# A change to a kernel

A Trainium2 kernel in raw Bass. Each change is traced through the code before it is run; then its result is given, and at the end why.

## The inputs

From the reference program:

~~~python
kernel_name = 'mk_gnn_preln_d2_gnn_r8_f81a59'
~~~

The reference program's inputs, by name, type and shape:

~~~text
x: float32 [6250, 256]
src: int32 [100000]
dst: int32 [100000]
edge_attr_256: float32 [100000, 256]
L0_gnn_u: float32 [64, 256]
L0_gnn_Wq: float32 [256, 256]
L0_gnn_bq: float32 [256]
L0_gnn_Wk: float32 [256, 256]
L0_gnn_bk: float32 [256]
L0_gnn_Wv: float32 [256, 256]
L0_gnn_bv: float32 [256]
L0_gnn_Wo: float32 [256, 256]
L0_gnn_bo: float32 [256]
L0_gnn_W1: float32 [256, 768]
L0_gnn_b1: float32 [256]
L0_gnn_W2: float32 [256, 256]
L0_gnn_b2: float32 [256]
L1_gnn_W1: float32 [256, 256]
L1_gnn_b1: float32 [256]
L1_gnn_Wn: float32 [512, 256]
L1_gnn_bn: float32 [256]
L1_gnn_w_param: float32 [256]
L1_gnn_b_param: float32 [256]
~~~

## The kernel

This version passes the check below. Parts that the changes do not touch are left out, as marked.

~~~python
import itertools
from contextlib import ExitStack
import concourse.bass as bass
from concourse import mybir
F32, F16 = mybir.dt.float32, mybir.dt.float16
I32, I16 = mybir.dt.int32, mybir.dt.int16
ALU = mybir.AluOpType
ACT = mybir.ActivationFunctionType
AX = mybir.AxisListType.X
P = 128
N, E, D = 6250, 100000, 256
HEADS = 8
DH = D // HEADS
KD = D // P
# ... lines 15 to 18 left out
SW = 128
NWS = -(-N // SW)
GROUPS = 5
SPREAD = 1
G1 = GROUPS - SPREAD
SORTS = G1 + GROUPS
EG = E // GROUPS
KP = 125
COLS = EG // KP
# ... lines 28 to 37 left out
SLOTS, TB = 5, 4
BEATS = -(-TILES // TB)
OHS = 12
# ... lines 41 to 55 stand in the diff
TURN_ATOM = FINAL_ATOM + 5
BIAS_ATOM = FINAL_ATOM + 9
ATOMS = FINAL_ATOM + 13
# ... lines 59 to 67 left out
EBLK = EB * P
EBLKS = -(-SPREAD * EG // EBLK)
# ... lines 70 to 82 left out
FIRST = 13
WBLOCK = 6
# ... lines 85 to 89 left out
VECS = ["bq", "bk", "bv", "bo", "b1", "lb1", "wp", "bp"]
class Chain:
    def __init__(self, eng, sem, base=0):
        self.eng, self.sem, self.base, self.n = eng, sem, base, 0
# ... lines 94 to 96 left out
    def sync(self):
        self.eng.wait_ge(self.sem, self.base + self.n)
    def do(self, ins):
        self.mark(ins)
        self.sync()
def gnn_program(nc, a, out):
    ctx = ExitStack()
    with ctx:
        def sb(name, shape, dt=F32):
            return ctx.enter_context(nc.sbuf_tensor(name, shape, dt))
        def sem(name):
            return ctx.enter_context(nc.semaphore(name))
        y0_dram = nc.dram_tensor("y0_scratch", (NW, P, CH), F32).ap()
# ... lines 110 to 115 stand in the diff
        store = sb("store", [P, (NW + 2 * CHB) * CH])
        oh = sb("oh", [P, CHB * CH])
        dist = sb("dist", [P, 2 * CH])
        msk = sb("msk", [P, NWS * COLS], F16)
        cum = sb("cum", [P, NWS * COLS], F16)
        hits = sb("hits", [P, BATCH * P], F16)
        win = sb("win", [P, SORTS * COLS], F16)
        v1 = sb("v1", [P, SORTS * COLS], F16)
        v2 = sb("v2", [P, SORTS * COLS], F16)
# ... lines 125 to 139 left out
        w1bT = sb("w1bT", [P, KD * D])
        w2T = sb("w2T", [P, KD * D])
# ... lines 142 to 145 left out
        ident = sb("ident", [P, P])
        tri = sb("tri", [P, P])
        ones = sb("ones", [P, P])
        zr = sb("zr", [P, BOTH], F16)
# ... lines 150 to 162 stand in the diff
        wexp = sb("wexp", [P, KD])
        rwexp = sb("rwexp", [P, KD])
        kv = sb("kv", [P, 2, KD])
        maskh = sb("maskh", [P, KD, HEADS])
        k8 = sb("k8", [P, KD, HEADS])
        v8 = sb("v8", [P, KD, HEADS])
        qk = sb("qk", [P, KD, HEADS])
        y9 = sb("y9", [P, KD, HEADS + 1])
        m9 = sb("m9", [HEADS + 1, D])
# ... lines 172 to 180 left out
        bank = [ctx.enter_context(nc.psum_tensor(f"bank{i}", [P, 512], F32)) for i in range(8)]
        pt, pS, pR, pA, pB = bank[0:4], bank[4], bank[5], bank[6], bank[7]
# ... lines 183 to 191 left out
        after = RING * D + BATCH * TILES
# ... lines 193 to 204 left out
        w1_raw, wo_raw, w2_raw = raw([P, 2, 3 * D]), raw([P, 2, D]), raw([P, 2, D])
# ... lines 206 to 208 left out
        vrow = raw([P, P])[0:2 * len(VECS), :]
        keys = msk[:, 0:4 * GROUPS * COLS].bitcast(I32)
# ... lines 211 to 216 stand in the diff
        zeros = pre[:, 0:10 * D]
        at = [0]
# ... lines 219 to 230 left out
        fold = [t[:, 2 * CH * c:2 * CH * (c + 1)].bitcast(F32) for t in (msk, cum) for c in range(FSLOTS // 2)]
        w1aT, w1cT, woT = slot2k(oh, 0), slot2k(oh, 1), slot2k(oh, 2)
# ... lines 233 to 237 left out
        def vec(name, k):
            c = 2 * VECS.index(name) + k
# ... lines 240 to 249 stand in the diff
        s_g = [sem(f"s_rows{b}") for b in range(SLOTS)]
        s_abs, s_oh, s_mm, s_acc = (sem(n) for n in ("s_abs", "s_oh", "s_mm", "s_acc"))
# ... lines 252 to 277 left out
        s_fl = [sem(f"s_y0load{i}") for i in range(CBODIES)]
        s_fs = sem("s_resultstore")
# ... lines 280 to 295 stand in the diff
        WORK = list(itertools.accumulate((job_weight(a) for a in range(ATOMS)), initial=0.0))
        def spread_over(budgets):
# ... lines 298 to 302 left out
        BLOCKS = spread_over([1.0] * (WBLOCK + 1) + [2.0] * (FIRST - WBLOCK - 1) + [0.76] * (EBLKS - 2 - FIRST)) + [range(0)] * 2
# ... lines 304 to 351 left out
        K = slice(0, KP)
        @block.sync
        def _(sp):
            whole = (EBLKS - 1) * EBLK
            sp.dma_start(raw_src[0:EBLKS - 1, :], a["src"][0:whole].rearrange("(r f) -> r f", r=EBLKS - 1)).then_inc(s_src, 16)
            sp.dma_start(raw_src[EBLKS - 1:EBLKS, 0:ELAST * EB], a["src"][whole:SPREAD * EG].unsqueeze(0)).then_inc(s_src, 16)
# ... lines 358 to 364 left out
            for n, key in enumerate(("src", "dst")):
                sp.dma_start(keys[0:KP, n * GROUPS * COLS:(n + 1) * GROUPS * COLS].rearrange("p (g f) -> p g f", g=GROUPS),
                             a[key].rearrange("(g p f) -> p g f", g=GROUPS, p=KP)).then_inc(s_keys, 16)
            for b in range(1, ESLOTS):
                edge_load(b)
            for n, name in enumerate(VECS):
                sp.dma_start(vrow[2 * n:2 * n + 2, :], a[name].rearrange("(k p) -> k p", k=2)).then_inc(s_vec, 16)
# ... lines 372 to 387 left out
            def x_norm(n):
                if n < CHB:
                    sp.wait_ge(s_bn0, NW)
# ... lines 391 to 400 stand in the diff
                if b + ESLOTS < EBLKS:
                    edge_load(b + ESLOTS)
# ... lines 403 to 405 left out
                elif chunk_of(b) is not None and chunk_of(b) + CHB < NW:
# ... lines 407 to 411 left out
            sp.wait_ge(s_z, 1)
            for r in range(COPIES):
# ... lines 414 to 419 stand in the diff
            def x_chunk(n):
                q = n % CHB
# ... lines 422 to 436 left out
            for n in range(NW + 3):
                if n < NW:
                    y0_store(n)
                if 1 <= n <= NW:
# ... lines 441 to 446 stand in the diff
                if n < LASTS:
                    sp.wait_ge(s_fy, n + 1)
# ... lines 449 to 466 left out
        def _(gp):
            gp.memset(zeros, 0.0).then_inc(s_zt, 1)
            gp.iota(rows0[0:KP, :], pattern=[[0, G1], [1, COLS]], base=0, channel_multiplier=COLS).then_inc(s_gi, 1)
            gp.iota(dec_a[:, :], pattern=[[1, 2 * P]], base=0, channel_multiplier=0).then_inc(s_gi, 1)
            gp.iota(dec_b[:, 0:2], pattern=[[P, 2]], base=0, channel_multiplier=1).then_inc(s_gi, 1)
            gp.memset(ones[:, :], 1.0).then_inc(s_gi, 1)
            gp.memset(zr[:, :], 0.0).then_inc(s_gi, 1)
            gp.wait_ge(s_gi, 5)
            gp.affine_select(out=tri[:, :], in_=ones[:, :], compare_op=ALU.is_gt, fill=0.0, base=0,
# ... lines 476 to 481 stand in the diff
                    gp.wait_ge(s_ix, b + 1)
                if j % 2 == 0:
                    gp.wait_ge(s_mg, t // 2 + 1)
                if nth_on_copy(t) == 0:
                    gp.wait_ge(s_zf[r], 16)
                else:
                    gp.wait_ge(s_sa[r], 16 * nth_on_copy(t))
                gp.indirect_dma_start(out=aggc_dram[r][:, :], out_offset=bass.IndirectOffsetOnAxis(ap=idx1[:, b, j:j + 1], axis=0),
                                      in_=merged[:, t // 2 % MSLOTS, (t % 2) * D:(t % 2 + 1) * D], in_offset=None,
                                      compute_op=ALU.add).then_inc(s_sa[r], 16)
            for r in range(COPIES):
                gp.wait_ge(s_sa[r], 16 * sum(copy_of(t) == r for t in range(ETILES)))
            gp.sem_inc(s_z, 1)
            gp.wait_ge(s_a1, 2 + NW)
            gp.wait_ge(s_ps, 16 * NW)
            def fold_piece(to, by, n):
                into, off = (aggc_dram[r].rearrange("(p c) f -> p (c f)", p=P)[:, n * PIECE:(n + 1) * PIECE] for r in (to, by))
                gp.dma_start(into, off, accum_op=ALU.add).then_inc(s_fa, 16)
            def gathers(table_dram, g):
                gp.wait_ge(s_dec, g + 1)
                stage = 0 if g < G1 else 1
                for t in range(TILES):
# ... lines 504 to 510 left out
                    if done:
                        gp.wait_ge(s_mm, done)
# ... lines 513 to 516 left out
                    if t % 8 == 7 and g < 2 and n < PIECES:
                        if g and n == 0:
                            gp.wait_ge(s_fa, 16 * PIECES)
# ... lines 520 to 522 left out
            def clear(n):
                gp.wait_ge(s_ys[n % CHB], 16 * (n // CHB) + 16)
                gp.memset(agg[:, n * CH:(n + 1) * CH], 0.0).then_inc(s_z2, 1)
            for n in range(NW):
                gp.wait_ge(s_h2, n + 1)
                at = agg[:, n * CH:(n + 1) * CH]
                gp.tensor_tensor(at, at, slot2k(ring, n % CHB), ALU.add).then_inc(s_y0, 1)
# ... lines 530 to 533 left out
            for q in range(CHB):
                gp.wait_ge(s_gs[q], 16 * CBODIES)
            gp.wait_ge(s_hs, 16 * NW)
            for g in range(G1, SORTS):
                gathers(g_dram[:, :], g)
            for n in range(LASTS):
                if n % CHB == 0:
                    gp.wait_ge(s_fl[n // CHB], 16 * CHB)
                    gp.wait_ge(s_nr, n // CHB + 1)
# ... lines 543 to 546 left out
                gp.wait_ge(s_o, n + 1)
                at = pre[:, n * CH:(n + 1) * CH]
                gp.tensor_tensor(at, at, agg[:, n * CH:(n + 1) * CH], ALU.add).then_inc(s_fy, 1)
        @block.scalar
        def _(act):
            act.wait_ge(s_zt, 1)
            for r in range(2):
                act.dma_start(aggc_dram[r].rearrange("(p c e) f -> p c (e f)", p=P, c=5),
                              zeros.unsqueeze(1).to_broadcast([P, 5, 10 * D])).then_inc(s_zf[r], 16)
# ... lines 556 to 558 left out
            act.dma_start(w1_raw, a["w1"].rearrange("(k p) f -> p k f", p=P)).then_inc(s_w, 16)
            act.dma_start(wo_raw, a["wo"].rearrange("(k p) f -> p k f", p=P)).then_inc(s_w, 16)
            act.dma_start(w2_raw, a["w2"].rearrange("(k p) f -> p k f", p=P)).then_inc(s_w, 16)
            act.dma_start(wq_raw, a["wq"].rearrange("(k p) f -> p k f", p=P)).then_inc(s_w, 16)
            for r in range(2, COPIES):
# ... lines 564 to 573 stand in the diff
                xq = slot2k(ring, n % CHB)
                for j in range(2):
                    k = n * 2 + j
# ... lines 577 to 579 left out
            def h_out(n):
                act.wait_ge(s_tp, n + CHB + 1)
                act.copy(slot2k(ring, CHB + n % 2), pt[0][:, :]).then_inc(s_hT, 1)
            def weights_out(n):
                act.wait_ge(s_wtr, n + 1)
                act.copy(w9[0:HEADS, n % 2, :], pt[0][0:HEADS, 0:WIN]).then_inc(s_w9, 1)
# ... lines 586 to 600 left out
            for b in range(EBLKS):
                n, last = chunk_of(b), after_chunk(b)
                if b == WBLOCK:
                    weights_ready()
                if b == FIRST - 1:
# ... lines 606 to 612 stand in the diff
                    act.activation(soft[:, 1, last % 2, :], soft[:, 0, last % 2, :], ACT.Exp).then_inc(s_e, 1)
                if n is not None:
                    h_out(n)
# ... lines 616 to 657 left out
            act.wait_ge(s_rank, G1 + 1)
# ... lines 659 to 732 left out
        def _(dve):
            def ts(o, i, a1, a2, o0, o1=None):
                return dve.tensor_scalar(o, i, a1, a2, o0, o1) if o1 is not None else dve.tensor_scalar(o, i, a1, a2, o0)
# ... lines 736 to 742 left out
            dve.wait_ge(s_gi, CONSTS)
# ... lines 744 to 755 left out
            dve.sem_inc(s_rows, 1)
            dve.wait_ge(s_srct, 1)
            pc.do(dve.tensor_copy(scol[:, :, :], pS[:, 0:ETILES].rearrange("p (j b) -> p j b", j=EB)))
            pc.mark(ts(dcol[:, :, :], scol[:, :, :], trash[:, :], None, ALU.subtract))
            pc.do(ts(key16[:, :, :], scol[:, :, :], float(KEY0), None, ALU.add))
            pc.do(dve.tensor_copy(skey[:, :, :], key16.bitcast(F16)[:, :, :]))
            dve.sem_inc(s_scol, 1)
            dve.wait_ge(s_keys, 32)
            pc.do(ts(part_a[K, :], sort_keys[K, :], 7, None, ALU.logical_shift_right))
            pc.do(dve.tensor_copy(win[K, :], part_a[K, :]))
            pc.do(ts(v2i[K, :], sort_keys[K, :], float(KEY0), None, ALU.add))
            half = G1 * COLS
# ... lines 768 to 776 stand in the diff
                        pc.mark(dve.tensor_tensor(dot[:, k, :], w[:, k, :], u_bc, ALU.mult))
                    pc.sync()
                    pc.do(dve.tensor_reduce(kv[:, n, :], dot, AX, ALU.add))
                    c = 2 * VECS.index(bias)
                    pc.do(dve.tensor_tensor(kv[:, n, :], kv[:, n, :], vcol[:, c:c + 2], ALU.add))
# ... lines 782 to 802 stand in the diff
                me, mo, qe, qo = (st[:, :, c] for c in (1, 4, 2, 5))
                pc.mark(dve.tensor_tensor(mean[:, :], me, mo, ALU.add))
                pc.mark(dve.tensor_tensor(var[:, :], me, mo, ALU.subtract))
                pc.mark(dve.tensor_tensor(nmr[:, :], qe, qo, ALU.add))
                pc.sync()
                pc.mark(dve.tensor_tensor(var[:, :], var[:, :], var[:, :], ALU.mult))
                pc.mark(ts(mean[:, :], mean[:, :], 0.5, None, ALU.mult))
                pc.mark(ts(nmr[:, :], nmr[:, :], 1.0 / D, EPS, ALU.mult, ALU.add))
                pc.sync()
                pc.do(dve.scalar_tensor_tensor(out=var[:, :], in0=var[:, :], scalar=0.25, in1=nmr[:, :],
                                               op0=ALU.mult, op1=ALU.add))
                dve.sem_inc(s_var, 1)
                dve.wait_ge(s_sq, which)
                pc.do(dve.reciprocal(rstd[:, :], rstd[:, :]))
                pc.do(dve.scalar_tensor_tensor(out=nmr[:, :], in0=mean[:, :], scalar=-1.0, in1=rstd[:, :],
# ... lines 818 to 853 stand in the diff
                    do(dve.tensor_tensor(cmpw[:, :, 0:NWS], iotac[:, :].unsqueeze(2).to_broadcast([P, 2, NWS]),
                                         firstj[:, :].unsqueeze(1).to_broadcast([P, 2, NWS]), ALU.is_ge))
                elif n == PLACE_ATOM + 7:
# ... lines 857 to 867 stand in the diff
                elif n == SPLIT_ATOM:
                    do(ts(dec_c[K, :], place[K, :], 7, None, ALU.logical_shift_right))
                    do(ts(place[K, :], place[K, :], P - 1, None, ALU.bitwise_and))
                elif n == SPLIT_ATOM + 1:
                    do(dve.tensor_copy(rtab[K, :], place[K, :]))
                    do(dve.tensor_copy(ttab[K, :], dec_c[K, :]))
                elif n == SPLIT_ATOM + 2:
                    pass
                elif n == SPLIT_ATOM + 3:
                    dve.sem_inc(s_rank, 1)
            first = Chain(dve, s_sort)
            def column_atom(sig, n):
# ... lines 880 to 893 left out
                elif op == 1:
                    if at:
                        dve.wait_ge(s_col, at)
                    dve.tensor_tensor(grid(hits[K, :], P), numbers(P), pairs(rtab, 0)(P), ALU.is_equal).then_inc(s_hit, 1)
# ... lines 898 to 903 left out
            def final_atom(sig, n):
                w128 = pR[:, 128:128 + JT]
                if n == 0:
                    dve.wait_ge(s_offr, sig + 1)
                    dve.scalar_tensor_tensor(out=jobtile, in0=w128, scalar=-1.0 / SW, in1=dec_a[:, 0:JT],
                                             op0=ALU.mult, op1=ALU.add).then_inc(s_lag, 1)
                    ts(off_all[:, sig % 2 * JW:sig % 2 * JW + JT], pR[0:1, 128:128 + JT], float(D // SW), None, ALU.mult)
                elif n == 1:
# ... lines 912 to 915 left out
                    ts(lagr[:, :], jobtile[0:1, :], float(sig * TILES), None, ALU.add).then_inc(s_lag, 1)
                elif n == 2:
                    dve.wait_ge(s_lag, 4 * sig + 2)
                    ts(lagr[:, :], lagr[:, :], RING - 1, None, ALU.bitwise_and).then_inc(s_lag, 1)
                elif n == 3:
                    dve.wait_ge(s_scat, sig + 1)
                    dve.tensor_copy(code[:, :], pS[:, 0:TILES]).then_inc(s_code, 1)
                    dve.tensor_copy(node16, pS[:, NLOC:NLOC + TILES]).then_inc(s_code, 1)
                    dve.wait_ge(s_lag, 4 * sig + 3)
                    ts(slot_all[:, sig % 2 * JW:sig % 2 * JW + JT], lagr[:, :], 8, None, ALU.logical_shift_left).then_inc(s_lag, 1)
                elif n == 4:
                    dve.wait_ge(s_code, 2 * sig + 1)
                    base = (SPREAD + sig) * EG if sig < G1 else 0
                    ts(idx_all[:, sig % 2 * TILES:(sig % 2 + 1) * TILES], codei[:, :], float(base - KEY0), float(base),
                       ALU.add, ALU.max).then_inc(s_dec, 1)
                    dve.wait_ge(s_code, 2 * sig + 2)
                    ts(nodes, node16i, float(KEY0), None, ALU.subtract).then_inc(s_node, 1)
                elif n == BIAS_ATOM - FINAL_ATOM - 1:
                    dve.wait_ge(s_turn, sig + 1)
                    dve.tensor_copy(turned[:, 0, :], pS[:, TURN:TURN + P])
                    dve.tensor_copy(turned[0:TREST, 1, :], pR[0:TREST, TURN:TURN + P]).then_inc(s_node, 1)
                elif n == ATOMS - FINAL_ATOM - 1:
# ... lines 938 to 940 left out
                    dve.sem_inc(s_off, 1)
# ... lines 942 to 949 left out
            def add_job(g, p):
# ... lines 951 to 964 left out
                dve.tensor_tensor(to, pt[n % TB][:, 0:D], to, ALU.add).wait_op(s_mm, n + 1, "sem-ge").then_inc(s_acc, 1)
# ... lines 966 to 987 left out
            def first_rows(b):
                dve.wait_ge(s_same, b + 1)
                dve.scalar_tensor_tensor(out=firsts[:, :, b], in0=seen[:, :, b], scalar=1.5, in1=dcol[:, :, b],
                                         op0=ALU.is_lt, op1=ALU.mult).then_inc(s_first, 1)
            def targets(b):
                dve.wait_ge(s_first, b + 1)
                ts(idx1[:, b, :], firsts[:, :, b], trash[:, :], None, ALU.add).then_inc(s_ix, 1)
# ... lines 995 to 999 left out
            def scores(n):
                dve.wait_ge(s_sc, n + 1)
                sc, d = soft[:, 2, n % 2, :].rearrange("p (j h) -> p j h", j=2), soft[:, 0, n % 2, :]
                dve.scalar_tensor_tensor(out=sc, in0=pt[0][:, 0:2 * HEADS].rearrange("p (j h) -> p j h", j=2),
                                         scalar=float(DH) ** -0.5, in1=sbias[:, :, :], op0=ALU.mult, op1=ALU.add).then_inc(s_scv, 1)
                dve.wait_ge(s_scv, n + 2)
                dve.tensor_tensor(d, soft[:, 2, n % 2, :], soft[:, 2, n % 2, :], ALU.subtract).then_inc(s_d, 1)
            def weights(n):
# ... lines 1008 to 1010 left out
                dve.tensor_tensor(soft[:, 1, n % 2, :], soft[:, 1, n % 2, :], soft[:, 2, n % 2, :], ALU.mult).then_inc(s_wg, 1)
# ... lines 1012 to 1040 left out
            def fold_in(n):
                dve.wait_ge(s_fc[n % FSLOTS], loads_before(n % FSLOTS) + 16 * (n // FSLOTS + 1))
                at = agg[:, n * CH:(n + 1) * CH]
                dve.tensor_tensor(at, fold[n % FSLOTS], at, ALU.add).then_inc(s_fi, 1)
            def add_sums(n):
# ... lines 1046 to 1048 left out
                dve.tensor_tensor(pc_, pt[n % 2][:, :], pc_, ALU.add).then_inc(s_t1, 1)
# ... lines 1050 to 1053 left out
            for n in range(NW):
# ... lines 1055 to 1062 left out
                dve.tensor_tensor(x2, x2, b2bc[:, :].unsqueeze(1).to_broadcast([P, 2, D]), ALU.add).then_inc(s_xb, 1)
                dve.wait_ge(s_xb, n + 1)
                dve.wait_ge(s_p2, n + 1)
                dve.tensor_tensor(agg[:, n * CH:(n + 1) * CH], pt[2 + n % 2][:, :], xq, ALU.add).then_inc(s_x1, 1)
# ... lines 1067 to 1072 left out
            def h2_out(n):
                dve.wait_ge(s_t2, n + 1)
                dve.tensor_copy(slot2k(oh, n % CHB), pt[n % 2][:, :]).then_inc(s_h2T, 1)
# ... lines 1076 to 1098 left out
            def ratio(n):
# ... lines 1100 to 1102 left out
                ts(slot2k(ring, q), sums_at[q][:, :], 1e-6, 0.9999999, ALU.max, ALU.min).then_inc(s_v4, 1)
            def unsigmoid(n):
                q = n % CHB
                dve.wait_ge(s_lnd, n + 1)
                dve.tensor_tensor(slot2k(ring, q), slot2k(ring, q), slot2k(oh, q), ALU.subtract).then_inc(s_dif, 1)
# ... lines 1108 to 1112 left out
            def bundle(n):
                dve.wait_ge(s_bm, n + CHB + 1)
                bc = bnbc[:, :].unsqueeze(1).to_broadcast([P, 2, D])
                dve.tensor_tensor(agg[:, n * CH:(n + 1) * CH].rearrange("p (j f) -> p j f", j=2),
                                  pt[n % CHB % 2][:, :].rearrange("p (j f) -> p j f", j=2), bc, ALU.add).then_inc(s_bd, 1)
            def scale(n):
# ... lines 1119 to 1123 left out
                ts(rtop[:, at], tops[:, at], 1e-30, None, ALU.max).then_inc(s_top, 1)
                dve.wait_ge(s_top, 2 * n + 2)
                dve.reciprocal(rtop[:, at], rtop[:, at]).then_inc(s_tr, 1)
            def norm_in(i):
                dve.wait_ge(s_sqd, CHB * (i + 1))
                at = slice(i * 2 * CHB, (i + 1) * 2 * CHB)
                ts(var[:, at], ss[:, at], 2.0 ** -100, None, ALU.max).then_inc(s_nv, 1)
            def norm_out(i):
# ... lines 1132 to 1138 left out
                dve.tensor_tensor(rstd[:, at], var[:, at], nmr[:, at], ALU.mult).then_inc(s_nr, 1)
# ... lines 1140 to 1157 left out
            for n in range(LASTS, NW):
                dve.wait_ge(s_o2, n - LASTS + 1)
                at = pre[:, n * CH:(n + 1) * CH]
                dve.tensor_tensor(at, at, agg[:, n * CH:(n + 1) * CH], ALU.add).then_inc(s_fy2, 1)
        @block.tensor
        def _(pe):
            for s, n in ((s_tp, CHB), (s_scv, 1), (s_a1, 2),
                         (s_pv, 2), (s_bm, CHB), (s_bd, 2)):
                pe.sem_inc(s, n)
            def mm(o, l, r, start, stop, skip=False):
                return pe.matmul(o, l, r, start=start, stop=stop, skip_group_check=skip)
            pe.wait_ge(s_gi, CONSTS)
            pe.wait_ge(s_rows, 1)
            for j in range(EB):
                r = pe.transpose(pS[:, j * EBLKS:(j + 1) * EBLKS],
# ... lines 1173 to 1212 stand in the diff
            def job_windows(alone):
                for j in range(2):
                    width = min(P, JT - j * P)
                    r = mm(pR[:, 128 + j * P:128 + j * P + width], w2c[:, j:j + 1].to_broadcast([P, P]), ident[:, 0:width],
                           alone, alone or j == 1, not alone)
                return r
            def turn_nodes(sig):
                pe.wait_ge(s_node, 2 * sig + 1)
                pe.transpose(pS[:, TURN:TURN + P], nodes[:, 0:P], ident[:, :])
                pe.transpose(pR[0:TREST, TURN:TURN + P], nodes[:, P:TILES], ident[:, :]).then_inc(s_turn, 1)
            def job_biases(sig):
                pe.wait_ge(s_pick, sig + 1)
                pe.wait_ge(s_node, 2 * sig + 2)
                mm(pR[:, 128:128 + JT], turned[:, 0, :], pick[:, 0, :], True, False, True)
# ... lines 1227 to 1232 stand in the diff
            def close_slots():
                mm(pS[:, 0:BOTH], zr[:, 0:P], zr[:, :], False, True, True).then_inc(s_scat, 1)
            def columns(sig, batch):
# ... lines 1236 to 1240 left out
                for a in range(BATCH // 2):
                    for i in range(2):
                        mm(pS[:, 0:TILES], column(ohr[K, b, 0, :], a, i), column(tmov[K, b, :], a, i), False, False, True)
# ... lines 1244 to 1252 stand in the diff
                if n >= 0 and n % COLUMN_OPS == COLUMN_OPS - 1 and n // COLUMN_OPS < BATCHES:
                    columns(sig, n // COLUMN_OPS)
# ... lines 1255 to 1258 left out
                elif a == BIAS_ATOM:
# ... lines 1260 to 1319 left out
            for b in range(EBLKS):
                n = chunk_of(b)
                atoms = BLOCKS[b]
                half = len(atoms) // 2
                if b == WBLOCK:
# ... lines 1325 to 1331 stand in the diff
                    weight_transpose(n - 1)
                elif n is None and chunk_of(b - CSTEP) == NW - 1:
                    weight_transpose(NW - 1)
                for k in atoms[:half]:
                    sort_atom(0, k)
                if b + 1 < EBLKS:
# ... lines 1338 to 1458 left out
            def bundle_product(n):
# ... lines 1460 to 1463 left out
                for j in range(2):
                    for k in range(2 * KD):
                        src = slot2k(ring, CHB + q) if k < KD else slot2k(ring, q)
# ... lines 1467 to 1493 left out
~~~

## The check

Each version is built for the chip and then run in the instruction-level simulator with its race detector on. The run must end, and the outputs must be finite and agree with the reference within bounds. A version can fail by a data race, a semaphore race, a deadlock, NaN or inf, wrong values, a read of memory that it has not written, or a refusal by the build. The simulator fills memory that was never written with NaN and refuses most reads of bytes that still belong to an earlier tile. The race detector takes semaphore waits and drains, with what follows from them, as order. Queue order serves between TensorE's matmuls and transposes, except in the row-tile case below; on another engine it does not order a compute instruction's write after an earlier compute instruction's read, whatever the distance. It also counts as data races, when nothing orders them, two engines on one PSUM bank and 32-partition quadrant, reads included; two matmuls from different row tiles of one tiling mode into one bank and quadrant; and two Pool instructions in which different Q7 cores both read or both write the same 16 partitions, the cores being counted from each operand's start partition. A wait on an engine's compute instruction covers its earlier compute instructions. Most reads of SBUF or PSUM bytes last written under another tensor's name are refused, padding included.

## Change 1, to the kernel above

~~~diff
--- before.py
+++ after.py
@@ -41,15 +41,16 @@
 QUAD = 4
 SEGS = 7
 WSEG = NWS // SEGS
-SLOTW = 2
 BATCH = 4
 BATCHES = COLS // BATCH
 COLUMN_OPS = 4
-SCAN_ATOM = SEGS
-COUNT_ATOM = SCAN_ATOM + -(-NWS // SLOTW)
-PLACE_ATOM = COUNT_ATOM + 2
-SLOT_ATOM = PLACE_ATOM + 9
-TREE_ATOM = SLOT_ATOM + -(-NWS // SLOTW)
+COUNT_ATOM = SEGS
+CC_ATOM = COUNT_ATOM + 3
+PLACE_ATOM = CC_ATOM + 5
+PRE_ATOM = PLACE_ATOM + 13
+PW = 3
+PRES = -(-NWS // PW)
+TREE_ATOM = PRE_ATOM + PRES
 SPLIT_ATOM = TREE_ATOM + 8
 RANK_ATOMS = SPLIT_ATOM + 4
 FINAL_ATOM = RANK_ATOMS + BATCHES * COLUMN_OPS + 5
@@ -110,6 +111,7 @@
         aggc_dram = [nc.dram_tensor(f"agg_copy{r}", (AROWS, D), F32).ap() for r in range(COPIES)]
         pre_dram = nc.dram_tensor("pre_scratch", (NW, P, CH), F32).ap()
         ht_dram = nc.dram_tensor("ht_scratch", (NW, P, CH), F32).ap()
+        brow_dram = nc.dram_tensor("column_starts", (2, NWS * COLS), F16).ap()
         g_dram = nc.dram_tensor("g_table", (NBLK * P, D), F32).ap()
         g_chunks = g_dram.rearrange("(c j p) f -> c p j f", p=P, j=2)
         agg = sb("agg", [P, NW * CH])
@@ -150,13 +152,14 @@
         iota1 = sb("iota1", [P, SW])
         iota2 = sb("iota2", [P, JT, 2], F16)
         iotac = sb("iotac", [P, 2])
-        cnt = sb("cnt", [P, NWS])
+        tri16 = sb("tri16", [P, P], F16)
+        pick16 = sb("pick16", [P, 2 * NWS - 1], F16)
+        startc = sb("startc", [P, 1])
         toti = sb("toti", [P, NWS], I32)
         totf = sb("totf", [P, NWS])
         endr = sb("endr", [P, NWS])
         startr = sb("startr", [P, NWS])
         firstj = sb("firstj", [P, NWS])
-        adj = sb("adj", [P, NWS])
         cmpw = sb("cmpw", [P, 2, NWS + 1])
         w2c = sb("w2c", [P, 2])
         vcol = sb("vcol", [P, 2 * len(VECS)])
@@ -211,6 +214,10 @@
         sort_keys = keys[:, SPREAD * COLS:2 * GROUPS * COLS]
         rows0 = msk[:, 4 * GROUPS * COLS:4 * GROUPS * COLS + 2 * G1 * COLS].bitcast(I32)
         part_a = cum[:, 0:2 * SORTS * COLS].bitcast(I32)
+        cumf = cum[:, :].bitcast(F32)
+        colcnt, colend, colstart = (cumf[0:NWS, n * COLS:(n + 1) * COLS] for n in range(3))
+        diag = cumf[0:NWS, 3 * COLS:3 * COLS + NWS]
+        brow = cum[0:NWS, 8 * COLS:10 * COLS]
         v2i = v2[:, :].bitcast(I16)
         v1i = v1[:, :].bitcast(I16)
         codei = code[:, :].bitcast(I16)
@@ -240,10 +247,14 @@
             return vcol[:, c:c + 1]
         s_keys, s_w, s_w3, s_vec = (sem(n) for n in ("s_keys", "s_w", "s_w3", "s_vec"))
         s_gi, s_p = sem("s_gpconst"), sem("s_vprologue")
-        s_vt, s_vc, s_wt, s_wtc, s_we = sem("s_vt"), sem("s_vc"), sem("s_wt"), sem("s_wtc"), sem("s_we")
-        s_k8, s_qk, s_qkc, s_y, s_yc, s_m, s_mc = (sem(n) for n in
-                                                    ("s_k8", "s_qk", "s_qkc", "s_y", "s_yc", "s_m", "s_mc"))
+        s_wt, s_wtc, s_we = sem("s_wt"), sem("s_wtc"), sem("s_we")
+        s_attv, s_attp = sem("s_attention_vector"), sem("s_attention_tensor")
+        VC, K8, QKC, YC, MC = range(1, 6)
+        VT, QK, Y, M = range(1, 5)
         s_sort, s_cnt, s_pre, s_w2, s_offr = (sem(n) for n in ("s_sort", "s_cnt", "s_pre", "s_w2", "s_offr"))
+        s_mask, s_cc, s_start, s_startd, s_startl = (sem(n) for n in
+                                                     ("s_mask", "s_colcount", "s_colstart", "s_startstore", "s_startload"))
+        s_pf, s_pfd = sem("s_prefix"), sem("s_placed")
         s_col, s_colmm, s_scat, s_dec = (sem(n) for n in ("s_col", "s_colmm", "s_scat", "s_dec"))
         s_hit, s_code, s_lag = sem("s_hit"), sem("s_code"), sem("s_lag")
         s_node, s_pick, s_turn, s_nl = (sem(n) for n in ("s_node", "s_pick", "s_turn", "s_jobbias"))
@@ -280,16 +291,14 @@
         s_o, s_fy, s_bn0, s_v4 = (sem(n) for n in ("s_o", "s_fy", "s_bn0", "s_v4"))
         s_o2, s_fy2 = sem("s_relu2"), sem("s_result2")
         s_top, s_tr = sem("s_top"), sem("s_rowscale")
-        CONSTS = 7
+        CONSTS = 10
         def job_weight(a):
-            if a < SCAN_ATOM:
-                return 0.75
             if a < COUNT_ATOM:
-                return 0.8
-            if SLOT_ATOM <= a < TREE_ATOM:
-                return 0.75
+                return 1.4
+            if PRE_ATOM <= a < TREE_ATOM:
+                return 0.65
             if a < RANK_ATOMS:
-                return 0.6 if TREE_ATOM <= a < SPLIT_ATOM else 0.25
+                return 0.6 if TREE_ATOM <= a < SPLIT_ATOM else 0.35
             if a < FINAL_ATOM - 5:
                 return 0.42
             return 0.3
@@ -391,10 +400,19 @@
                 else:
                     sp.wait_ge(s_tp, n - CHB + 1 + CHB)
                 x_rows(n)
+            def column_starts(sig):
+                sp.wait_ge(s_start, sig + 1)
+                sp.dma_start(brow_dram.rearrange("r (w c) -> w r c", w=NWS),
+                             brow.rearrange("w (r c) -> w r c", r=2)).then_inc(s_startd, 16)
+                sp.wait_ge(s_startd, 16 * (sig + 1))
+                sp.dma_start(msk[KP:KP + 2, :], brow_dram[:, :]).then_inc(s_startl, 16)
+            starts_block = next(b for b in range(EBLKS) if PLACE_ATOM + 3 in BLOCKS[b])
             def pre_store(n):
                 sp.wait_ge(s_pv, 2 + n + 1)
                 sp.dma_start(pre_dram[n], pre[:, n * CH:(n + 1) * CH]).then_inc(s_ps, 16)
             for b in range(EBLKS):
+                if b == starts_block:
+                    column_starts(0)
                 for n in (2 * b + CHB, 2 * b + CHB + 1):
                     if n < NW:
                         x_stat(n)
@@ -414,6 +432,8 @@
                 for n in range(sum(FILLS[:r]), sum(FILLS[:r + 1])):
                     sp.dma_start(agg[:, n * CH:(n + 1) * CH].rearrange("p (j f) -> p j f", j=2),
                                  aggc_dram[0].rearrange("(c j p) f -> c p j f", p=P, j=2)[n]).then_inc(s_zf[r], 16)
+            for sig in range(1, G1 + 1):
+                column_starts(sig)
             sp.wait_ge(s_a1, 2 + NW)
             sp.wait_ge(s_mm, JOBS1)
             sp.wait_ge(s_ps, 16 * NW)
@@ -441,6 +461,8 @@
                     ht_store(n - 1)
                 if n >= 3:
                     g_store(n - 3)
+            for sig in range(G1 + 1, SORTS):
+                column_starts(sig)
             sp.wait_ge(s_mm, len(ORDER))
             sp.wait_ge(s_hs, 16 * NW)
             def result(n):
@@ -476,6 +498,11 @@
                              pattern=[[1, P]], channel_multiplier=-1).then_inc(s_gi, 1)
             gp.affine_select(out=ident[:, :], in_=ones[:, :], compare_op=ALU.is_equal, fill=0.0, base=0,
                              pattern=[[1, P]], channel_multiplier=-1).then_inc(s_gi, 1)
+            gp.memset(pick16[:, :], 0.0).then_inc(s_gi, 1)
+            gp.wait_ge(s_gi, 8)
+            gp.memset(pick16[:, NWS - 1:NWS], 1.0).then_inc(s_gi, 1)
+            gp.affine_select(out=tri16[:, :], in_=tri[:, :], compare_op=ALU.is_gt, fill=1.0, base=KP,
+                             pattern=[[0, P]], channel_multiplier=-1).then_inc(s_gi, 1)
             for t in range(ETILES):
                 b, j, r = t // EB, t % EB, copy_of(t)
                 if j == 0:
@@ -564,10 +591,10 @@
                 act.dma_start(aggc_dram[r].rearrange("(p c e) f -> p c (e f)", p=P, c=5),
                               zeros.unsqueeze(1).to_broadcast([P, 5, 10 * D])).then_inc(s_zf[r], 16)
             def weights_ready():
-                for n, (dst, src) in enumerate(((w1aT, pt[0]), (w1bT, pt[2]), (w1cT, pt[3]), (w2T, pS), (woT, pt[0]))):
+                for n, (dst, src) in enumerate(((w1aT, pt[0]), (w1bT, pt[2]), (w1cT, pt[3]), (w2T, pt[2]), (woT, pt[0]))):
                     act.wait_ge(s_wt, n + 1)
                     act.copy(dst[:, 0:CH] if n in (0, 2, 4) else dst[:, :], src[:, :]).then_inc(s_wtc, 1)
-                act.wait_ge(s_vc, 1)
+                act.wait_ge(s_attv, VC)
                 act.activation(wexp[:, :], vcol[:, 2 * VECS.index("wp"):2 * VECS.index("wp") + 2], ACT.Exp).then_inc(s_we, 1)
             def norm_relu(n):
                 act.wait_ge(s_xl[n % CHB], XLOADS + 16 * (n // CHB) + 16)
@@ -606,7 +633,7 @@
                     act.wait_ge(s_var, 1)
                     act.activation(rstd[:, :], var[:, :], ACT.Sqrt).then_inc(s_sq, 1)
                     act.wait_ge(s_ln, 1)
-                    act.wait_ge(s_qkc, 1)
+                    act.wait_ge(s_attv, QKC)
                     norm_relu(0)
                 if last is not None:
                     act.wait_ge(s_d, last + 1)
@@ -768,9 +795,9 @@
             pc.mark(ts(v1i[K, 0:half], rows0[K, :], float(KEY0), None, ALU.add))
             pc.do(ts(v1i[K, half:], keys[K, 0:GROUPS * COLS], float(KEY0), None, ALU.add))
             def weights_ready():
-                dve.wait_ge(s_vt, 1)
-                dve.tensor_copy(vcol[:, :], pR[:, 0:2 * len(VECS)]).then_inc(s_vc, 1)
-                dve.wait_ge(s_vc, 1)
+                dve.wait_ge(s_attp, VT)
+                dve.tensor_copy(vcol[:, :], pR[:, 0:2 * len(VECS)]).then_inc(s_attv, 1)
+                dve.wait_ge(s_attv, VC)
                 dve.wait_ge(s_w, 16 * 7)
                 for n, (w, bias, dst) in enumerate(((wk_raw, "bk", k8), (wv_raw, "bv", v8))):
                     for k in range(KD):
@@ -782,21 +809,21 @@
                     for k in range(KD):
                         pc.mark(ts(dst[:, k, :], maskh[:, k, :], kv[:, n, k:k + 1], None, ALU.mult))
                     pc.sync()
-                dve.sem_inc(s_k8, 1)
-                dve.wait_ge(s_qk, 1)
+                dve.sem_inc(s_attv, 1)
+                dve.wait_ge(s_attp, QK)
                 pc.mark(dve.tensor_copy(qk[:, :, :], pR[:, 384:384 + KD * HEADS].rearrange("p (k h) -> p k h", k=KD)))
                 for j in range(2):
                     pc.mark(ts(sbias[:, j, :], pR[:, 416:416 + HEADS], float(DH) ** -0.5, None, ALU.mult))
                 pc.sync()
-                dve.sem_inc(s_qkc, 1)
-                dve.wait_ge(s_y, 1)
+                dve.sem_inc(s_attv, 1)
+                dve.wait_ge(s_attp, Y)
                 pc.mark(dve.tensor_copy(y9[:, :, 0:HEADS], pR[:, 448:448 + KD * HEADS].rearrange("p (k h) -> p k h", k=KD)))
                 for k in range(KD):
                     pc.mark(dve.tensor_copy(y9[:, k, HEADS:HEADS + 1], vec("bo", k)))
                 pc.sync()
-                dve.sem_inc(s_yc, 1)
-                dve.wait_ge(s_m, 1)
-                dve.tensor_copy(m9[:, :], pt[2][0:HEADS + 1, 0:D]).then_inc(s_mc, 1)
+                dve.sem_inc(s_attv, 1)
+                dve.wait_ge(s_attp, M)
+                dve.tensor_copy(m9[:, :], pt[2][0:HEADS + 1, 0:D]).then_inc(s_attv, 1)
                 dve.wait_ge(s_we, 1)
                 pc.do(dve.reciprocal(rwexp[:, :], wexp[:, :]))
             def ln_coefs(which):
@@ -818,36 +845,46 @@
                                                op0=ALU.mult, op1=ALU.mult))
                 dve.sem_inc(s_ln, 1)
             m3 = msk[K, :].rearrange("p (w f) -> p w f", w=NWS)
-            c3 = cum[K, :].rearrange("p (w f) -> p w f", w=NWS)
             p3 = cum[K, :].bitcast(I16).rearrange("p (w f) -> p w f", w=NWS)
             def rank_atom(sig, chain, n):
                 do = chain.mark
                 cols = slice(sig * COLS, (sig + 1) * COLS)
-                if not (n < SCAN_ATOM or SCAN_ATOM < n < COUNT_ATOM or SLOT_ATOM < n < TREE_ATOM):
+                if not (n < CC_ATOM or PRE_ATOM < n < TREE_ATOM):
                     chain.sync()
-                if n < SCAN_ATOM:
-                    for w in range(n * WSEG, (n + 1) * WSEG):
-                        do(ts(m3[:, w, :], win[K, cols], float(w), None, ALU.is_equal))
-                elif n < COUNT_ATOM:
-                    for w in range((n - SCAN_ATOM) * SLOTW, min((n - SCAN_ATOM) * SLOTW + SLOTW, NWS)):
-                        do(dve.tensor_tensor_scan(c3[:, w, :], m3[:, w, :], m3[:, w, :], 0.0, ALU.add, ALU.max))
-                elif n == COUNT_ATOM:
-                    dve.tensor_copy(cnt[K, :], c3[:, :, COLS - 1]).then_inc(s_cnt, 1)
-                elif n == COUNT_ATOM + 1:
+                if n < COUNT_ATOM:
+                    w0 = n * WSEG
+                    r = dve.tensor_tensor(m3[:, w0:w0 + WSEG, :].rearrange("p w (f i) -> p w f i", i=2),
+                                          win[K, cols].rearrange("p (f i) -> p f i", i=2).unsqueeze(1).to_broadcast([KP, WSEG, COLS // 2, 2]),
+                                          iota2[K, w0:w0 + WSEG, :].unsqueeze(2).to_broadcast([KP, WSEG, COLS // 2, 2]), ALU.is_equal)
+                    r.then_inc(s_mask, 1)
+                elif n < CC_ATOM:
+                    pass
+                elif n == CC_ATOM:
+                    dve.wait_ge(s_cc, sig + 1)
+                    do(dve.tensor_copy(colcnt, pS[0:NWS, 0:COLS]))
+                elif n == CC_ATOM + 1:
+                    do(dve.tensor_tensor_scan(colend, colcnt, colcnt, 0.0, ALU.add, ALU.max))
+                elif n == CC_ATOM + 2:
+                    ts(diag, ident[0:NWS, 0:NWS], colend[:, COLS - 1:COLS], None, ALU.mult).then_inc(s_cnt, 1)
+                elif n == CC_ATOM + 3:
+                    do(dve.tensor_tensor(colstart, colend, colcnt, ALU.subtract))
+                elif n == CC_ATOM + 4:
                     pass
                 elif n == PLACE_ATOM:
                     dve.wait_ge(s_pre, sig + 1)
                     do(dve.tensor_copy(totf[:, :], pR[:, 64:64 + NWS]))
+                    do(dve.tensor_copy(startc[0:NWS, :], pR[0:NWS, 0:1]))
                 elif n == PLACE_ATOM + 1:
+                    do(ts(colstart, colstart, startc[0:NWS, :], None, ALU.add))
                     do(dve.tensor_tensor_scan(endr[:, :], totf[:, :], totf[:, :], 0.0, ALU.add, ALU.max))
                 elif n == PLACE_ATOM + 2:
+                    do(dve.tensor_copy(brow[:, 0:COLS], colstart))
                     do(dve.tensor_tensor(startr[:, :], endr[:, :], totf[:, :], ALU.subtract))
                 elif n == PLACE_ATOM + 3:
+                    dve.tensor_tensor(brow[:, COLS:], colstart, brow[:, 0:COLS], ALU.subtract).then_inc(s_start, 1)
                     do(dve.tensor_copy(toti[:, :], startr[:, :]))
-                    do(dve.tensor_tensor(adj[K, :], pR[K, 0:NWS], startr[K, :], ALU.add))
                 elif n == PLACE_ATOM + 4:
                     do(ts(toti[:, :], toti[:, :], 7, None, ALU.logical_shift_right))
-                    do(ts(adj[K, :], adj[K, :], 1.0, None, ALU.subtract))
                 elif n == PLACE_ATOM + 5:
                     do(dve.tensor_tensor(firstj[:, :], toti[:, :], dec_a[:, 0:NWS], ALU.add))
                 elif n == PLACE_ATOM + 6:
@@ -857,11 +894,17 @@
                     do(dve.tensor_reduce(w2c[:, :], cmpw[:, :, 0:NWS], AX, ALU.add))
                 elif n == PLACE_ATOM + 8:
                     ts(w2c[:, :], w2c[:, :], float(SW), float(SW), ALU.mult, ALU.subtract).then_inc(s_w2, 1)
+                elif n < PRE_ATOM:
+                    pass
                 elif n < TREE_ATOM:
-                    for w in range((n - SLOT_ATOM) * SLOTW, min((n - SLOT_ATOM) * SLOTW + SLOTW, NWS)):
-                        do(dve.scalar_tensor_tensor(out=p3[:, w, :], in0=c3[:, w, :], scalar=adj[K, w:w + 1],
-                                                    in1=m3[:, w, :], op0=ALU.add, op1=ALU.mult))
+                    i = n - PRE_ATOM
+                    w0, w1 = i * PW, min(i * PW + PW, NWS)
+                    dve.wait_ge(s_pf, sig * PRES + i + 1)
+                    dve.tensor_tensor(cum[K, w0 * COLS:w1 * COLS].bitcast(I16), (pS, pR)[i % 2][K, 0:(w1 - w0) * COLS],
+                                      msk[K, w0 * COLS:w1 * COLS], ALU.mult).then_inc(s_pfd, 1)
                 elif n < SPLIT_ATOM:
+                    if n == TREE_ATOM:
+                        dve.wait_ge(s_pfd, (sig + 1) * PRES)
                     to, count, by = ((0, 12, 24), (12, 12, 24), (0, 12, 12), (0, 6, 6), (0, 3, 3), (0, 1, 48), (1, 1, 1), (0, 1, 1))[n - TREE_ATOM]
                     target = place[K, :].unsqueeze(1) if n == SPLIT_ATOM - 1 else p3[:, to:to + count, :]
                     do(dve.tensor_tensor(target, p3[:, to:to + count, :], p3[:, to + by:to + by + count, :], ALU.add))
@@ -1173,40 +1216,60 @@
                                  src_rows[0:EBLKS, :].rearrange("r (p j) -> r j p", j=EB)[:, j, :], ident[0:EBLKS, 0:EBLKS])
             r.then_inc(s_srct, 1)
             def weights_ready():
+                if CC_ATOM + 3 < BLOCKS[WBLOCK].start:
+                    pe.wait_ge(s_start, 1)
+                pe.wait_ge(s_pfd, len(range(PRE_ATOM, min(BLOCKS[WBLOCK].start, TREE_ATOM))))
                 pe.wait_ge(s_vec, 16 * len(VECS))
                 nv = 2 * len(VECS)
-                pe.transpose(pR[:, 0:nv], vrow[:, :], ident[0:nv, 0:nv]).then_inc(s_vt, 1)
+                pe.transpose(pR[:, 0:nv], vrow[:, :], ident[0:nv, 0:nv]).then_inc(s_attp, 1)
                 pe.wait_ge(s_w, 16 * 7)
-                for n, (w, c0, p) in enumerate(((w1_raw, 0, pt[0]), (w1_raw, 2, pt[2]), (w1_raw, 4, pt[3]), (w2_raw, 0, pS),
+                for n, (w, c0, p) in enumerate(((w1_raw, 0, pt[0]), (w1_raw, 2, pt[2]), (w1_raw, 4, pt[3]), (w2_raw, 0, pt[2]),
                                                 (wo_raw, 0, pt[0]))):
-                    if n == 4:
-                        pe.wait_ge(s_wtc, 1)
+                    if n >= 3:
+                        pe.wait_ge(s_wtc, 2)
                     for k in range(KD):
                         for m in range(KD):
                             r = pe.transpose(p[:, k * D + m * P:k * D + (m + 1) * P], w[:, m, (c0 + k) * P:(c0 + k + 1) * P],
                                              ident[:, :])
                     r.then_inc(s_wt, 1)
-                pe.wait_ge(s_k8, 1)
+                pe.wait_ge(s_attv, K8)
                 for b in range(KD):
                     for k in range(KD):
                         mm(pR[:, 384 + b * HEADS:384 + (b + 1) * HEADS], wq_raw[:, k, b * P:(b + 1) * P], k8[:, k, :], k == 0, k == 1)
                 for k in range(KD):
                     r = mm(pR[:, 416:416 + HEADS], vec("bq", k).to_broadcast([P, P]), k8[:, k, :], k == 0, k == 1)
-                r.then_inc(s_qk, 1)
+                r.then_inc(s_attp, 1)
                 pe.wait_ge(s_wtc, 5)
-                pe.wait_ge(s_qkc, 1)
+                pe.wait_ge(s_attv, QKC)
                 for b in range(KD):
                     for k in range(KD):
                         r = mm(pR[:, 448 + b * HEADS:448 + (b + 1) * HEADS], wT(woT, k, b), v8[:, k, :], k == 0, k == 1)
-                r.then_inc(s_y, 1)
-                pe.wait_ge(s_yc, 1)
+                r.then_inc(s_attp, 1)
+                pe.wait_ge(s_attv, YC)
                 for b in range(KD):
                     r = mm(pt[2][0:HEADS + 1, 0:D], y9[:, b, :], wTk(w1cT, b), b == 0, b == 1)
-                r.then_inc(s_m, 1)
+                r.then_inc(s_attp, 1)
+            def column_counts(sig, part):
+                pe.wait_ge(s_mask, sig * SEGS + part + 1)
+                for w in range(part * WSEG, (part + 1) * WSEG):
+                    r = mm(pS[0:NWS, 0:COLS], pick16[K, NWS - 1 - w:2 * NWS - 1 - w], msk[K, w * COLS:(w + 1) * COLS],
+                           w == 0, w == NWS - 1, True)
+                if part == SEGS - 1:
+                    r.then_inc(s_cc, 1)
             def rank_sums(sig):
                 pe.wait_ge(s_cnt, sig + 1)
-                mm(pR[0:KP, 0:NWS], tri[0:KP, 0:KP], cnt[0:KP, :], True, True)
-                mm(pR[:, 64:64 + NWS], ones[0:KP, :], cnt[0:KP, :], True, True).then_inc(s_pre, 1)
+                mm(pR[0:NWS, 0:1], tri[0:NWS, 0:NWS], colend[:, COLS - 1:COLS], True, True)
+                mm(pR[:, 64:64 + NWS], ones[0:NWS, :], diag, True, True).then_inc(s_pre, 1)
+            def led(sig, a):
+                return a if sig == 0 and a == BLOCKS[WBLOCK].start else a - 1
+            def prefix(sig, i):
+                w0, w1 = i * PW, min(i * PW + PW, NWS)
+                if i == 0:
+                    pe.wait_ge(s_startl, 16 * (sig + 1))
+                elif i >= 2:
+                    pe.wait_ge(s_pfd, sig * PRES + i - 1)
+                mm((pS, pR)[i % 2][K, 0:(w1 - w0) * COLS], tri16[0:KP + 2, 0:KP], msk[0:KP + 2, w0 * COLS:w1 * COLS], True, True
+                   ).then_inc(s_pf, 1)
             def rank_offsets(sig):
                 pe.wait_ge(s_w2, sig + 1)
                 job_windows(True).then_inc(s_offr, 1)
@@ -1227,6 +1290,7 @@
                 mm(pR[:, 128:128 + JT], turned[0:TREST, 1, :], pick[0:TREST, 1, :], False, False, True)
                 job_windows(False).then_inc(s_nl, 1)
             def open_slots(sig):
+                pe.wait_ge(s_pfd, (sig + 1) * PRES)
                 if sig:
                     pe.wait_ge(s_dec, sig)
                 mm(pS[:, 0:BOTH], zr[:, 0:P], zr[:, :], True, False, True)
@@ -1244,9 +1308,15 @@
                         r = mm(pS[:, NLOC:NLOC + TILES], column(ohr[K, b, 1, :], a, i), column(tmov[K, b, :], a, i), False, False, True)
                 r.then_inc(s_colmm, 1)
             def sort_atom(sig, a):
-                if a == COUNT_ATOM + 2:
+                if 1 <= a <= SEGS:
+                    column_counts(sig, a - 1)
+                elif a == CC_ATOM + 3:
                     rank_sums(sig)
-                elif a == RANK_ATOMS:
+                if PRE_ATOM <= a < TREE_ATOM and led(sig, a) == a:
+                    prefix(sig, a - PRE_ATOM)
+                if PRE_ATOM <= a + 1 < TREE_ATOM and led(sig, a + 1) == a:
+                    prefix(sig, a + 1 - PRE_ATOM)
+                if a == RANK_ATOMS:
                     open_slots(sig)
                     rank_offsets(sig)
                 n = a - RANK_ATOMS - LAG
@@ -1325,7 +1395,7 @@
                     weights_ready()
                 if n is not None:
                     if n == 0:
-                        pe.wait_ge(s_mc, 1)
+                        pe.wait_ge(s_attv, MC)
                     h_transpose(n)
                 sum_rows(b)
                 if n:
~~~

### Trace

1. The diff, hunk by hunk.
- Constants: `SLOTW` goes. With NWS=49, COLS=160 and WSEG=7 the atoms become COUNT=7, CC=10, PLACE=15, PRE=28, PRES=17, TREE=45, SPLIT=53, RANK=57.
- New DRAM `brow_dram` [2, 7840] F16.
- SBUF: `tri16`, `pick16`, `startc` in; `cnt`, `adj` out.
- Views of `cum`: `colcnt`, `colend`, `colstart`, `diag`, `brow`.
- Semaphores: nine attention ones become `s_attv`/`s_attp`; seven others are added.
- `CONSTS` 10; job weights.
- SP: `column_starts(sig)` at three places.
- Pool: builds `pick16` and `tri16`.
- ACT: w2 is copied from `pt[2]`.
- DVE: attention waits; rank atoms rewritten.
- PE: weights, `column_counts`, `rank_sums`, `prefix`, `led`, `open_slots`, `sort_atom`.

2. Space and semaphores. SBUF grows by 256+194+4 and loses 392 bytes per partition, so about 62 bytes net. Nine semaphores go and nine arrive. The views: as F32, `colcnt` 0:160, `colend` 160:320, `colstart` 320:480, `diag` 480:529; `brow` takes F16 columns 1280:1600, which are F32 640:800. Nothing overlaps.

3. Pool constants. The earlier increments reach 7 with `tri` and `ident`; the `pick16` memset makes 8, and `gp.wait_ge(s_gi, 8)` orders both the memset of column 48 and the read of `tri`. The last two make 10, as `CONSTS` says. `tri16` keeps `tri` where 125-p > 0 and is 1.0 at partitions 125 to 127, so all 127 rows read later are written.

4. Merged semaphores. DVE raises `s_attv` to 1 (vcol), 2 (k8), 3 (qk), 4 (y9), 5 (m9), in that order, with a wait on VC or `pc.sync()` before each `sem_inc`. PE raises `s_attp` to 1..4 with its transposes and matmuls. Each has a single producer, and the waits before DVE's `sem_inc`s keep its increments in order, so each threshold names one event.

5. Weight transposes. n=3 now uses `pt[2]`, also used at n=1. PE waits `s_wtc` 2, meaning ACT has copied `pt[0]` and `pt[2]`; n=4 into `pt[0]` follows that same wait. `m9` in `pt[2]` comes after `s_wtc` 5.

6. Masks and counts. DVE writes 7 windows per atom and increments `s_mask`; PE part p waits `sig*7+p+1`. `pick16[K, 48-w:97-w]` has its one at column w, so window w lands on PSUM row w of `pS[0:49,0:160]`. Only w=0 has start. Would another start in bank pS between parts clear the bits? The w2 transposes left pS, and the slot matmuls of a sort come at atom 57 and later, so no printed user intervenes. Against the previous sort's DVE reads of pS, the first part waits on a mask that follows them on DVE.

7. Arithmetic. `colend` is the running count per window, `diag` spreads the totals, `ones` × `diag` gives the totals in every row, `tri[0:49,0:49]` gives window starts. `colstart` is end minus count plus start. It is below 20001, and F16 high plus a remainder of at most 8 is exact. The prefix adds earlier partitions of the column, strictly, so the old minus one correctly vanishes. Products up to 19999 fit I16. The order inside a window becomes column-major, still a valid permutation.

8. Starts through DRAM. `brow` high is marked, then synced at PLACE+3; the low half raises `s_start`. SP stores, waits `s_startd`, loads into `msk[125:127]`, all 7840 columns, raising `s_startl`. Prefix 0 waits `16*(sig+1)`. For the next sort, `s_start` on DVE follows waits on every `s_pf`, hence the earlier load and PE reads. Closed.

9. Overwriting cum. Product i=0 writes columns 0:480, and i=2 and i=3 overwrite part of `brow`. The DMA read finished before `s_startl`, which precedes `s_pf`; DVE reads of `colstart` precede `s_start`, on the same path. PE reads of `colend` and `diag` precede `s_pre`. The WAR on msk for the next masks is met by `dve.wait_ge(s_pfd, (sig + 1) * PRES)` at TREE.

10. PSUM alternation. Prefix i uses pS for even i, pR for odd, 480 columns (160 at i=16). From i=2 it waits `s_pfd` for product i-2. For i=0 and 1, earlier DVE reads of pS (CC) and pR (PLACE) precede `s_start`. `open_slots` waits for all 17 products. The product has one PSUM input and an SBUF output, legal for DVE. The Trainium skill allows VectorE PSUM reads and counts same bank and quadrant accesses of two engines as a collision; these waits keep them apart.

11. `weights_ready` against pR, and a possible deadlock. PE waits `s_start` 1 when atom 13 lies before block 6; would DVE have passed atom 18? EB is not printed; `scol` needs ETILES = EB*EBLKS, which with pairs of tiles fits EB=4, EBLKS=40. Work totals about 107 and budgets 7+12+19=38, so block 6 starts near 16.9: 9.8 after atom 6, then 0.35 each, about atom 27 or 28. Atom 18 (14.0) lies in about block 4 or 5. With start 28, `led` holds prefix 0 back to atom 28; the `s_pfd` threshold is 0. With EBLKS=32 the start is about 32, also past 18. PE leaves pR only after `YC`, so prefix 1 follows DVE's reads.

12. SP ordering. In the block loop SP stops at the start of `starts_block` until DVE's atom 18; loads for earlier blocks and ESLOTS ahead are already issued. Sorts 1..4 stand after the fills of `agg`. If fills waited for gathers of group 1, sort 1 could not finish; but stage 0 jobs add into `agg`, so the fills must precede them. Lines before them are left out. Sorts 5..8 come after the g stores and before the wait on all of `s_mm`. PE's waits name earlier DVE atoms: prefix i at atom 27+i needs product i-2 at 26+i.

13. Unseen: where `iota2` is written, and who else reads pR in the job bias step. The printed lines give no fault there.

14. Forecast: no fault was found. The riskiest new access is PE's read of `msk[125:127]` through a DRAM trip, closed by `pe.wait_ge(s_startl, 16 * (sig + 1))`; next is the pR sharing at block 6, closed by the `s_start` and `s_pfd` waits. The version is expected to pass.

Verdict before the run: it passes the check (chance of passing: 77 in 100).

### Result

The version passed the check. It also gave the right result on a Trainium2 chip.

## Why change 1 passed

A near version failed with a data race:

~~~text
PsumBankConflict: PSUM bank conflict (core 0): PE WRITE(bank5) and the earlier DVE READ(bank5) both use PSUM bank 5, partitions 0-31, and nothing orders them: the earlier instruction is DVE instruction #93 and engine PE is only synchronized with DVE instructions through #89.
Prior Instruction I-16433 : DVE TensorCopy out=[dt.float32@startc_set:[[1, 49], [1, 1]]] in=[dt.float32@bank5_set:[[512, 49], [1, 1]]]  update:S[s_sort]++1
[cut]
~~~

From that version to this one:

~~~diff
--- before.py
+++ after.py
@@ -1217,4 +1217,6 @@
             r.then_inc(s_srct, 1)
             def weights_ready():
+                if CC_ATOM + 3 < BLOCKS[WBLOCK].start:
+                    pe.wait_ge(s_start, 1)
                 pe.wait_ge(s_pfd, len(range(PRE_ATOM, min(BLOCKS[WBLOCK].start, TREE_ATOM))))
                 pe.wait_ge(s_vec, 16 * len(VECS))
~~~

The easiest place to break is bank 5, `pR`, at block `WBLOCK`. In `PLACE_ATOM`, where DVE already read it for `totf`, the change adds a second read (`dve.tensor_copy(startc[0:NWS, :], pR[0:NWS, 0:1])`), and PE's `weights_ready` then transposes the vectors into `pR[:, 0:nv]`.

The near version lacked only `if CC_ATOM + 3 < BLOCKS[WBLOCK].start: pe.wait_ge(s_start, 1)`. Its message names DVE #93, the `startc` copy from bank5, against a PE write with PE synchronized only through #89. The PE instruction is not named; likely it is that first transpose.

The remaining `s_pfd` wait did not cover #93. Any product it could count stands later on DVE than `startc`, so its threshold there was evidently 0.

`s_start` is raised at `PLACE_ATOM + 3`, after both `pR` reads of `PLACE_ATOM`; a wait on an engine's compute instruction covers its earlier compute instructions. The guard makes PE wait only where `rank_sums(0)`, sent at `CC_ATOM + 3`, lies before that block. That alone is not enough: DVE must also reach `PLACE_ATOM + 3` before its own `weights_ready`, which waits for PE's `VT`. The place of that call is not printed; step 11 estimates atom 18 before block 6, and the run ended without a deadlock.

The deciding rule is that two engines on one bank and 32-partition quadrant need an order, reads included. It comes from the message and the PSUM page of the Trainium skill, which reports errors and wrong data on trn2. The near version on a chip: not run. This version's chip result was right.

The trace in hindsight. Step 11 decided it, with step 10: it set `weights_ready` against `pR`, found `s_start` reachable before block 6, and saw the `s_pfd` threshold fall to 0. Recounted: 9 semaphores out and 9 in, 62 bytes net, work 107.0, atom 18 ending at 14.0, a block 6 start of 16.9 for 40 blocks.

Step 11 rested on a guess, EB=4 and EBLKS=40, since EB is not printed. The near message supports a zero threshold, hence a start of at most 28. Steps 12 and 13 left open the lines before the fills, `iota2` and the job bias step; the pass settles these for the simulator, and the right chip result shows no harm there.

To carry over. When a change adds a VectorE read of a PSUM bank that TensorE later reuses for unrelated work, check that the reuse waits on something after the last read, and evaluate any computed wait threshold, since one that comes to 0 orders nothing.
